# A change to a kernel

A Trainium2 kernel in Tile. Each change is traced through the code before it is run; then its result is given, and at the end why.

## The inputs

From the reference program:

~~~python
kernel_name = 'mk_pixart_seq_d1_seqx_r2_67aa4b'
~~~

The reference program's inputs, by name, type and shape:

~~~text
x: float32 [16, 1024, 512]
ctx_1024: float32 [16, 64, 512]
cond_1024: float32 [16, 512]
L0_xcond_Wq: float32 [512, 512]
L0_xcond_bq: float32 [512]
L0_xcond_Wkv: float32 [512, 1024]
L0_xcond_bkv: float32 [1024]
L0_xcond_Wp: float32 [512, 512]
L0_xcond_bp: float32 [512]
L0_xcond_Wss_q: float32 [512, 1024]
L0_xcond_bss_q: float32 [1024]
L0_xcond_Wss_kv: float32 [512, 1024]
L0_xcond_bss_kv: float32 [1024]
~~~

## The kernel

This version passes the check below.

~~~python
import math
from contextlib import ExitStack
import concourse.bass as bass
import concourse.tile as tile
from concourse import mybir
from concourse._compat import with_exitstack
from concourse.masks import make_identity
F32 = mybir.dt.float32
AF = mybir.ActivationFunctionType
ALU = mybir.AluOpType
AX = mybir.AxisListType
PSUM = bass.MemoryType.PSUM
P = 128
EPS = 1e-5
@with_exitstack
def cross_attention_block(
    ctx: ExitStack,
    tc: tile.TileContext,
    x: bass.AP,
    context: bass.AP,
    cond: bass.AP,
    w_q: bass.AP,
    b_q: bass.AP,
    w_kv: bass.AP,
    b_kv: bass.AP,
    w_p: bass.AP,
    b_p: bass.AP,
    w_ss_q: bass.AP,
    b_ss_q: bass.AP,
    w_ss_kv: bass.AP,
    b_ss_kv: bass.AP,
    out: bass.AP,
):
    nc = tc.nc
    B, LQ, H = x.shape
    LKV = context.shape[1]
    NH = 16
    DH = H // NH
    NC = H // P
    HPC = P // DH
    TB = 512
    NT = TB // P
    BPB = LQ // TB
    NB = B * BPB
    NJ = TB // 32
    HK = LKV // 2
    SCALE = 1.0 / math.sqrt(DH)
    assert H == 512 and 2 * LKV == P and BPB == 2 and NC == 4 and HPC == 4 and B == 16
    const = ctx.enter_context(tc.tile_pool(name="const", bufs=1))
    xpool = ctx.enter_context(tc.tile_pool(name="xpool", bufs=2))
    hpool = ctx.enter_context(tc.tile_pool(name="hpool", bufs=1))
    qpool = ctx.enter_context(tc.tile_pool(name="qpool", bufs=2))
    big = ctx.enter_context(tc.tile_pool(name="big", bufs=1))
    rpool = ctx.enter_context(tc.tile_pool(name="rpool", bufs=1))
    opool = ctx.enter_context(tc.tile_pool(name="opool", bufs=1))
    kvpool = ctx.enter_context(tc.tile_pool(name="kvpool", bufs=1))
    dram = ctx.enter_context(tc.tile_pool(name="dram", bufs=2, space=bass.MemoryType.DRAM))
    small = ctx.enter_context(tc.tile_pool(name="small", bufs=3))
    ps_s = ctx.enter_context(tc.tile_pool(name="ps_s", bufs=2, space=PSUM))
    ps_m = ctx.enter_context(tc.tile_pool(name="ps_m", bufs=1, space=PSUM))
    ctx.enter_context(tc.manual_schedule())
    nc.scalar.preload_act_table_set("natural_log_exp_and_others")
    ring = [0, 1, 2, 3]
    def bank(name, k=None):
        if k is None:
            k = ring.pop(0)
            ring.append(k)
        return ps_m.tile([P, TB], F32, tag=f"mm{k}", name=name)
    early = opool.tile([P, NC, TB], F32, tag="ot", name="early").rearrange("p c n -> p (c n)")
    room = [0]
    def early_tile(p, n):
        room[0] += n
        return early[:p, room[0] - n : room[0]]
    c_sb = early_tile(B, H)
    nc.sync.dma_start(c_sb, cond)
    ctx_tiles, x_tiles, r_tiles = {}, {}, {}
    def load_context(b):
        t = kvpool.tile([P, H], F32, tag="ctx", name=f"ctx_{b}")
        nc.sync.dma_start(t, context[b : b + 2].rearrange("b k h -> (b k) h"))
        ctx_tiles[b] = t
    def rows_of(a, i):
        b, s = divmod(i, BPB)
        return a[b, s * TB : (s + 1) * TB, :].rearrange("(t p) h -> p t h", p=P)
    def load_x(i):
        t = xpool.tile([P, NT, H], F32, tag="r" if i == 3 else "x", name=f"x_{i}")
        nc.sync.dma_start(t, rows_of(x, i))
        x_tiles[i] = t
    def load_residual(i):
        tag = "r" if i < NB - 1 else "x"
        r = xpool.tile([P, NT, H], F32, tag=tag, name=f"r_{i}")
        nc.sync.dma_start(r, rows_of(x, i))
        r_tiles[i] = r
    w_ss = {}
    def load_scale_shift(name, w):
        for j in range(2):
            t = big.tile([P, NC, H], F32, tag=f"big{len(w_ss)}", name=f"wss_{name}_{j}")
            nc.sync.dma_start(t, w[:, j * H : (j + 1) * H].rearrange("(c p) o -> p c o", p=P))
            w_ss[name, j] = t
    load_x(0)
    NBR = 6 * NC
    brow = early_tile(NBR, P)
    at = 0
    for src, n in ((b_ss_q, 2 * NC), (b_ss_kv, 2 * NC), (b_q, NC), (b_kv[0:H], NC)):
        nc.sync.dma_start(brow[at : at + n, :], src.rearrange("(r f) -> r f", f=P))
        at += n
    load_scale_shift("q", w_ss_q)
    w_q_sb = const.tile([P, NC, H], F32, name="w_q_sb")
    nc.sync.dma_start(w_q_sb, w_q.rearrange("(c p) o -> p c o", p=P))
    load_context(0)
    load_x(1)
    load_scale_shift("kv", w_ss_kv)
    w_kv_sb = const.tile([P, NC, 2 * H], F32, name="w_kv_sb")
    nc.sync.dma_start(w_kv_sb, w_kv.rearrange("(c p) o -> p c o", p=P))
    b_v_sb = const.tile([P, P], F32, name="b_v_sb")
    def load_value_bias():
        for c in range(NC):
            b = b_kv[H + c * P : H + (c + 1) * P].rearrange("(o h) -> o h", o=1)
            nc.sync.dma_start(b_v_sb[c * 32 : (c + 1) * 32, :], b.to_broadcast([32, P]))
    b_p_sb = const.tile([P, H], F32, name="b_p_sb")
    w_p_sb = const.tile([P, NC, H], F32, name="w_p_sb")
    def load_projection_bias():
        nc.sync.dma_start(b_p_sb, b_p.rearrange("(o h) -> o h", o=1).to_broadcast([P, H]))
    def load_projection():
        nc.sync.dma_start(w_p_sb, w_p.rearrange("(c p) o -> p c o", p=P))
    ident = const.tile([P, P], F32, name="ident")
    make_identity(nc, ident)
    eps_sb = const.tile([P, 1], F32, name="eps_sb")
    nc.vector.memset(eps_sb, EPS)
    ln_half = const.tile([P, 1], F32, name="ln_half")
    nc.vector.memset(ln_half, -math.log(2.0))
    BW = 32
    silu_t = early_tile(P, NC * BW).rearrange("p (c b) -> p c b", c=NC)
    nc.vector.memset(silu_t, 0.0)
    pc = bank("pc")
    for c in range(NC):
        nc.tensor.transpose(
            pc[:, c * B : (c + 1) * B], c_sb[:, c * P : (c + 1) * P], ident[:B, :B]
        )
    pcv = pc[:, : NC * B].rearrange("p (c b) -> p c b", c=NC)
    den = early_tile(P, NC * B).rearrange("p (c b) -> p c b", c=NC)
    nc.scalar.activation(den, pcv, AF.Exp, scale=-1.0)
    nc.vector.tensor_scalar_add(den, den, 1.0)
    nc.vector.reciprocal(den, den)
    nc.vector.tensor_tensor(silu_t[:, :, :B], pcv, den, ALU.mult)
    bias_t = const.tile([P, NBR], F32, name="bias_t")
    bq_t = bias_t[:, 4 * NC : 5 * NC]
    bk_t = bias_t[:, 5 * NC : 6 * NC]
    def biases():
        pb = bank("pb")
        nc.tensor.transpose(pb[:, :NBR], brow, ident[:NBR, :NBR])
        nc.vector.tensor_copy(bias_t, pb[:, :NBR])
    ss, ssr = {}, {}
    def scale_shift_rows(name, h):
        pss = bank(f"pss_{name}_{h}")
        for c in range(NC):
            for p in range(NC):
                nc.tensor.matmul(
                    pss[32 * p : 32 * p + 32, :P],
                    lhsT=silu_t[:, c, :],
                    rhs=w_ss[name, h][:, c, p * P : (p + 1) * P],
                    start=(c == 0),
                    stop=(c == NC - 1),
                )
        ssr[name, h] = early_tile(P, P)
        nc.vector.tensor_copy(ssr[name, h], pss[:, :P])
    def scale_shift(name, off, h):
        pst = bank(f"pst_{name}_{h}")
        nc.tensor.transpose(pst[:, :P], ssr.pop((name, h)), ident)
        if h == 0:
            ss[name] = const.tile([P, 2 * NC, BW], F32, name=f"ss_{name}")
        at = h * NC
        t = ss[name][:, at : at + NC, :]
        nc.vector.tensor_tensor(
            t,
            pst[:, :P].rearrange("f (p b) -> f p b", p=NC),
            bias_t[:, off + at : off + at + NC].unsqueeze(2).to_broadcast([P, NC, BW]),
            ALU.add,
        )
        if h == 0:
            nc.vector.tensor_scalar_add(t, t, 1.0)
    def row_stats(mv, r):
        bs = small.tile([P, 6], F32, tag="bs", name="bs")
        nc.vector.bn_stats(bs, r)
        nc.vector.bn_aggr(mv, bs)
    def rstd_of(mv, n, tag, apart):
        most = NT + 1 if tag == "q" else 1
        rstd = small.tile([P, 2, most], F32, tag=f"rstd{tag}", name=f"rstd{tag}")
        work = small.tile([P, 4, most], F32, tag=f"work{tag}", name=f"work{tag}")
        whole, rstd, work = rstd, rstd[:, :, :n], work[:, :, :n]
        half, w, ve, minus = (work[:, k, :] for k in range(4))
        mean, var = mv[:, :, 0], mv[:, :, 1]
        nc.scalar.activation(half, var, AF.Ln, bias=eps_sb)
        nc.scalar.activation(half, half, AF.Exp, scale=-0.5, bias=ln_half)
        if apart:
            nc.scalar.activation(w, half, AF.Square, scale=2.0)
            nc.scalar.activation(ve, var, AF.Identity, bias=eps_sb)
            nc.scalar.mul(minus, mean, -1.0)
            nc.gpsimd.tensor_tensor(w, ve, w, ALU.mult)
            nc.gpsimd.tensor_scalar(w, w, -1.0, 3.0, ALU.mult, ALU.add)
            nc.gpsimd.tensor_tensor(rstd[:, 0, :], w, half, ALU.mult)
            nc.gpsimd.tensor_tensor(rstd[:, 1, :], rstd[:, 0, :], minus, ALU.mult)
        else:
            tt = nc.vector.scalar_tensor_tensor
            tt(w, half, -4.0, half, ALU.mult, ALU.mult)
            tt(w, var, EPS, w, ALU.add, ALU.mult)
            tt(rstd[:, 0, :], w, 3.0, half, ALU.add, ALU.mult)
            tt(rstd[:, 1, :], rstd[:, 0, :], -1.0, mean, ALU.mult, ALU.mult)
        return whole
    q_mv, q_rstd, kv_rstd = {}, {}, {}
    def q_stats(i, ts=range(NT), kvb=None):
        if ts[0] == 0:
            q_mv[i] = small.tile([P, NT + 1, 2], F32, tag="mvq", name=f"mvq_{i}")
        for t in ts:
            row_stats(q_mv[i][:, t, :], x_tiles[i][:, t, :])
        if kvb is not None:
            row_stats(q_mv[i][:, NT, :], ctx_tiles[kvb])
    def q_scale(i, kvb=None):
        n = NT if kvb is None else NT + 1
        q_rstd[i] = rstd_of(q_mv.pop(i)[:, :n, :], n, "q", i > 2)
        if kvb is not None:
            kv_rstd[kvb] = (q_rstd[i], NT)
    kv_mv = {}
    def kv_stats(b):
        kv_mv[b] = small.tile([P, 1, 2], F32, tag="mvk", name=f"mvk_{b}")
        row_stats(kv_mv[b][:, 0, :], ctx_tiles[b])
    def kv_scale(b):
        kv_rstd[b] = (rstd_of(kv_mv.pop(b), 1, "k", b > 0), 0)
    def normalise(dst, src, rstd, j):
        nc.scalar.activation(
            dst, src, AF.Identity, bias=rstd[:, 1, j : j + 1], scale=rstd[:, 0, j : j + 1]
        )
    def hidden(i, ts):
        for t in ts:
            normalise(x_tiles[i][:, t, :], x_tiles[i][:, t, :], q_rstd[i], t)
    def residual(i, ts=range(NT)):
        for t in ts:
            nc.gpsimd.tensor_add(r_tiles[i][:, t, :], r_tiles[i][:, t, :], b_p_sb)
    k_tiles, v_tiles, xk_tiles, hk_tiles = {}, {}, {}, {}
    def context_hidden(b):
        hk = kvpool.tile([P, H], F32, tag="hk", name=f"hk_{b}")
        normalise(hk, ctx_tiles.pop(b), *kv_rstd.pop(b))
        hk_tiles[b] = hk
    def spare(name):
        return ps_s.tile([P, 2, TB], F32, tag="s", name=name)[:, 0, :]
    def context_turned(b, pt):
        hk = hk_tiles.pop(b)
        for c in range(NC):
            nc.tensor.transpose(pt[:, c * P : (c + 1) * P], hk[:, c * P : (c + 1) * P], ident)
        xk_tiles[b] = kvpool.tile([P, NC, P], F32, tag="xk", name=f"xk_{b}")
    pkt_tiles = {}
    def context_scaled(b):
        pkt_tiles[b] = spare(f"pkt_{b}")
        context_turned(b, pkt_tiles[b])
    def by_batch(t):
        return t.rearrange("p c (j k) -> p c j k", j=2)
    def of_batches(b, at):
        t = ss["kv"][:, at : at + NC, b : b + 2]
        return t.unsqueeze(3).to_broadcast([P, NC, 2, LKV])
    def context_scale(b):
        pt = pkt_tiles.pop(b).rearrange("p (c k) -> p c k", c=NC)
        nc.vector.tensor_tensor(by_batch(xk_tiles[b]), by_batch(pt), of_batches(b, 0), ALU.mult)
    def context_shift(b):
        xk = by_batch(xk_tiles[b])
        nc.gpsimd.tensor_tensor(xk, xk, of_batches(b, NC), ALU.add)
    def context_features(b):
        pt = bank(f"pkt_{b}")
        context_turned(b, pt)
        xk = xk_tiles[b]
        sk = ss["kv"]
        for c in range(NC):
            for j in range(2):
                at = c * P + j * LKV
                nc.scalar.activation(
                    xk[:, c, j * LKV : (j + 1) * LKV],
                    pt[:, at : at + LKV],
                    AF.Identity,
                    scale=sk[:, c, b + j : b + j + 1],
                    bias=sk[:, NC + c, b + j : b + j + 1],
                )
    pk_tiles = {}
    def key_products(b, pk):
        xk = xk_tiles[b]
        pk_tiles[b] = pk
        for o in range(NC):
            for c in range(NC):
                nc.tensor.matmul(
                    pk[:, o * P : (o + 1) * P],
                    lhsT=w_kv_sb[:, c, o * P : (o + 1) * P],
                    rhs=xk[:, c, :],
                    start=(c == 0),
                    stop=(c == NC - 1),
                )
    def key_tiles(b):
        pk = pk_tiles.pop(b)
        kt = kvpool.tile([P, NC, P], F32, tag="kt", name=f"kt_{b}", bufs=2)
        nc.vector.tensor_tensor(
            kt,
            pk.rearrange("p (c k) -> p c k", c=NC),
            bk_t.unsqueeze(2).to_broadcast([P, NC, P]),
            ALU.add,
        )
        for j in range(2):
            k_tiles[b + j] = kt[:, :, j * LKV : (j + 1) * LKV]
    pv_tiles = {}
    def keys(b):
        key_products(b, bank(f"pk_{b}"))
        key_tiles(b)
    def value_products(b, pv=None):
        xk = xk_tiles.pop(b)
        pv = bank(f"pv_{b}") if pv is None else pv
        pv = pv.rearrange("p (j z f) -> p j z f", j=2, z=2)
        for j in range(2):
            for z in range(2):
                at = j * LKV + z * HK
                for k in range(NC):
                    for c in range(NC):
                        nc.tensor.matmul(
                            pv[c * 32 : (c + 1) * 32, j, z, :],
                            lhsT=xk[:, k, at : at + HK],
                            rhs=w_kv_sb[:, k, H + c * P : H + (c + 1) * P],
                            start=(k == 0),
                            stop=(k == NC - 1),
                        )
        pv_tiles[b] = pv
    def value_tiles(b):
        pv = pv_tiles.pop(b)
        for j in range(2):
            vt = kvpool.tile([P, 2, P], F32, tag="vt", name=f"vt_{b + j}", bufs=4)
            nc.vector.tensor_tensor(
                vt, pv[:, j], b_v_sb.unsqueeze(1).to_broadcast([P, 2, P]), ALU.add
            )
            v_tiles[b + j] = vt
    xt_tiles, qt_tiles, wq_tiles, ht_tiles = {}, {}, {}, {}
    bqs = const.tile([P, NC, BW], F32, name="bqs")
    bqs_rows = early_tile(P, P)
    def query_bias_rows():
        pbq = bank("pbq")
        for c in range(NC):
            for o in range(NC):
                nc.tensor.matmul(
                    pbq[32 * o : 32 * o + 32, :P],
                    lhsT=ss["q"][:, NC + c, :],
                    rhs=w_q_sb[:, c, o * P : (o + 1) * P],
                    start=(c == 0),
                    stop=(c == NC - 1),
                )
        nc.vector.tensor_copy(bqs_rows, pbq[:, :P])
    def query_bias():
        pbt = bank("pbt")
        nc.tensor.transpose(pbt[:, :P], bqs_rows, ident)
        nc.vector.tensor_tensor(
            bqs,
            pbt[:, :P].rearrange("p (o b) -> p o b", o=NC),
            bq_t.unsqueeze(2).to_broadcast([P, NC, BW]),
            ALU.add,
        )
    def query_weights(b):
        t = qpool.tile([P, NC, H], F32, tag="wq", name=f"wq_{b}")
        if b:
            scale = ss["q"][:, :NC, b : b + 1].to_broadcast([P, NC, H])
            nc.gpsimd.tensor_tensor(t, w_q_sb, scale, ALU.mult)
        else:
            for c in range(NC):
                scale = ss["q"][:, c, b : b + 1]
                if c % 2:
                    nc.vector.tensor_scalar_mul(t[:, c, :], w_q_sb[:, c, :], scale)
                else:
                    nc.scalar.mul(t[:, c, :], w_q_sb[:, c, :], scale)
        wq_tiles[b] = t
    def turn(i, ts):
        if ts[0] == 0:
            pool, tag = (big, "big2") if i == 2 else (hpool, "ht")
            ht_tiles[i] = pool.tile([P, 4, NC, NT, 32], F32, tag=tag, name=f"ht_{i}")
        for t in ts:
            nc.vector.transpose(
                ht_tiles[i][:, :, :, t, :].rearrange("p k c b -> p c k b"),
                x_tiles[i][:, t, :].rearrange("p (c k b) -> p c k b", c=NC, k=4),
            )
        if ts[-1] == NT - 1:
            x_tiles.pop(i)
    def move(i):
        ht = ht_tiles.pop(i)
        xt = qpool.tile([P, 4, NC, NT * 32], F32, tag="xt", name=f"xt_{i}")
        for k in range(4):
            for g in range(4):
                (nc.gpsimd if i in (1, 2, 3, 5) and k % 2 else nc.sync).dma_start(
                    xt[32 * k : 32 * k + 32, g],
                    ht[32 * g : 32 * g + 32, k].rearrange("p c t b -> p c (t b)"),
                )
        xt_tiles[i] = xt
    def first_features(ts):
        if 0 in ts:
            xt_tiles[0] = qpool.tile([P, 4, NC, P], F32, tag="xt", name="xt_0")
        for t in ts:
            pt = bank(f"pxt_{t}")
            for c in range(NC):
                nc.tensor.transpose(
                    pt[:, c * P : (c + 1) * P], x_tiles[0][:, t, c * P : (c + 1) * P], ident
                )
            dst = xt_tiles[0][:, t].rearrange("p c n -> p (c n)")
            if t % 2:
                nc.vector.tensor_copy(dst, pt)
            else:
                nc.scalar.copy(dst, pt)
        if ts[-1] == NT - 1:
            x_tiles.pop(0)
    pq_tiles = {}
    def queries(i, o, later=False):
        xt, b = xt_tiles[i], i // BPB
        w = wq_tiles.get(b, w_q_sb)
        pq = bank(f"pq_{i}_{o}")
        for c in range(NC):
            nc.tensor.matmul(
                pq.rearrange("p (g n) -> p g n", g=4),
                lhsT=w[:, c, o * P : (o + 1) * P],
                rhs=xt[:, :, c, :],
                start=(c == 0),
                stop=(c == NC - 1),
            )
        pq_tiles[i, o] = pq
        if not later:
            queried(i, o)
    def queried(i, o):
        pq, b = pq_tiles.pop((i, o)), i // BPB
        if o == 0:
            tag = "vb" if i == 1 else "qt"
            qt_tiles[i] = qpool.tile([P, NC, TB], F32, tag=tag, name=f"qt_{i}", bufs=1)
        dst = qt_tiles[i][:, o, :]
        if i > 0:
            dst = dst.rearrange("p (t g b) -> p g t b", t=NT, g=4)
            pq = pq.rearrange("p (g t b) -> p g t b", g=4, t=NT)
        bias = bqs[:, o, b : b + 1] if b in wq_tiles else bq_t[:, o : o + 1]
        nc.scalar.activation(dst, pq, AF.Identity, bias=bias)
    def scale_features(i, cs=range(NC)):
        xt, b = xt_tiles[i], i // BPB
        for c in cs:
            nc.scalar.activation(
                xt[:, :, c, :],
                xt[:, :, c, :],
                AF.Identity,
                scale=ss["q"][:, c, b : b + 1],
                bias=ss["q"][:, NC + c, b : b + 1],
            )
    HO, HT, HC = H // 2, TB // 2, NC // 2
    sums_of = {}
    def query_half(m, k):
        return w_q_sb[:, k * HC : (k + 1) * HC, m * HO : (m + 1) * HO]
    def query_weight_sums():
        t = qpool.tile([P, 4, HC, HO], F32, tag="wq", name="wq_sums")
        sums_of["wq"] = t
        tt = nc.gpsimd.tensor_tensor
        tt(t[:, 0], query_half(1, 0), query_half(1, 1), ALU.add)
        tt(t[:, 1], t[:, 0], query_half(0, 0), ALU.subtract)
        tt(t[:, 2], query_half(0, 0), query_half(1, 0), ALU.subtract)
        tt(t[:, 3], query_half(0, 1), t[:, 1], ALU.subtract)
    def feature_half(i, k, n):
        return xt_tiles[i][:, 2 * n : 2 * n + 2, k * HC : (k + 1) * HC, :]
    def feature_sums(i):
        if "xt" not in sums_of:
            sums_of["xt"] = qpool.tile([P, 4, 2, HC, P], F32, tag="wq", name="xt_sums")
        t = sums_of["xt"]
        tt = nc.gpsimd.tensor_tensor
        b12 = feature_half(i, 0, 1)
        tt(t[:, 0], feature_half(i, 1, 1), b12, ALU.subtract)
        tt(b12, b12, feature_half(i, 0, 0), ALU.subtract)
        tt(t[:, 1], feature_half(i, 1, 1), b12, ALU.subtract)
        tt(t[:, 2], feature_half(i, 1, 0), t[:, 1], ALU.subtract)
    qa = {}
    def query_product(i, n):
        w, t = sums_of["wq"], sums_of["xt"]
        a, x = {
            1: (query_half(0, 0), feature_half(i, 0, 0)),
            2: (query_half(0, 1), feature_half(i, 1, 0)),
            3: (w[:, 3], feature_half(i, 1, 1)),
            4: (query_half(1, 1), t[:, 2]),
            5: (w[:, 0], feature_half(i, 0, 1)),
            6: (w[:, 1], t[:, 1]),
            7: (w[:, 2], t[:, 0]),
        }[n]
        k = 0 if n in (1, 6, 5, 3) else 1
        new = n in (1, 7)
        if new:
            qa[k] = bank(f"pq_{i}_{n}", k)
        for m in range(2):
            for c in range(HC):
                nc.tensor.matmul(
                    qa[k][:, m * HT : (m + 1) * HT].rearrange("p (g n) -> p g n", g=2),
                    lhsT=a[:, c, m * P : (m + 1) * P],
                    rhs=x[:, :, c, :],
                    start=new and m == 0 and c == 0,
                    stop=c == HC - 1,
                    skip_group_check=True,
                )
    def query_seed(i):
        qa[1] = bank(f"pq_{i}_2", 1)
        nc.scalar.copy(qa[1], qa[0])
    def query_places(i, n, k, m):
        pq = qa[k][:, m % 2 * HT : (m % 2 + 1) * HT]
        dst = qt_tiles[i][:, m, :].rearrange("p (t g b) -> p g t b", t=NT, g=4)
        return (
            pq.rearrange("p (g t b) -> p g t b", g=2, t=NT),
            dst[:, 2 * n : 2 * n + 2],
        )
    def query_out(i, n):
        k, m, h = {2: (1, 0, 0), 6: (0, 1, 0), 7: (1, 1, 1), 3: (0, 0, 1)}[n]
        if n == 2:
            qt_tiles[i] = qpool.tile([P, NC, TB], F32, tag="qt", name=f"qt_{i}", bufs=1)
        for o in (2 * m, 2 * m + 1):
            src, dst = query_places(i, h, k, o)
            nc.scalar.activation(dst, src, AF.Identity, bias=bq_t[:, o : o + 1])
    def query_added(i, n):
        k, h = {5: (0, 1), 4: (1, 0)}[n]
        for o in (2, 3):
            src, dst = query_places(i, h, k, o)
            nc.vector.tensor_tensor(dst, src, dst, ALU.add)
    s_tiles, m_tiles = {}, {}
    def scores(i, z, crossed=False):
        kt, qt = k_tiles[i // BPB], qt_tiles[i]
        pss = [ps_s.tile([P, 2, TB], F32, tag="s", name=f"ps_{i}_{z}_{e}") for e in range(2)]
        for r in range(HPC):
            rows = slice(32 * r, 32 * r + 32)
            for c in range(NC):
                nc.tensor.matmul(
                    pss[r // 2][32 * c : 32 * c + 32, r % 2, :],
                    lhsT=kt[rows, c, z * HK : (z + 1) * HK],
                    rhs=qt[rows, c, :],
                    start=True,
                    stop=True,
                )
        if z == 0:
            m_tiles[i] = small.tile([P, 2, HPC, NJ], F32, tag="m2", name=f"m2_{i}")
        s_sb = big.tile([P, HPC, TB], F32, tag=f"big{i % 2 * 2 + z}", name=f"s_{i}_{z}")
        def maximum(e):
            nc.vector.tensor_reduce(
                m_tiles[i][:, z, 2 * e : 2 * e + 2, :],
                pss[e].rearrange("p r (j a) -> p r j a", a=32),
                AX.X,
                ALU.max,
                apply_transpose=True,
            )
        def copied(e):
            nc.scalar.copy(s_sb[:, 2 * e : 2 * e + 2, :], pss[e])
        for step in (
            ((maximum, 0), (copied, 1), (maximum, 1), (copied, 0))
            if crossed
            else ((maximum, 0), (copied, 0), (maximum, 1), (copied, 1))
        ):
            step[0](step[1])
        s_tiles[i, z] = s_sb
    def both(dst, src, op):
        nc.vector.tensor_reduce(dst, src.rearrange("p z r j -> p (r j) z"), AX.X, op)
    def spread(i, src, name, other=False):
        if other:
            t = qpool.tile([P, 4, NC, NT * 32], F32, tag="xt", name=name)
            t = t.rearrange("p g c n -> p (g c n)")
        else:
            t = rpool.tile([P, HPC * TB], F32, tag="spread", name=name)
        nc.vector.transpose(t, src.unsqueeze(2).to_broadcast([P, HPC * NJ, 32]))
        return t.rearrange("p (r q) -> p r q", r=HPC)
    mb_tiles = {}
    def maxima(i):
        m = small.tile([P, HPC * NJ], F32, tag="m", name=f"m_{i}")
        both(m, m_tiles.pop(i), ALU.max)
        mb_tiles[i] = spread(i, m, f"mb_{i}", other=i == NB - 1)
    def subtract(i, eng=nc.gpsimd, zs=(0, 1)):
        for z in zs:
            eng.tensor_tensor(s_tiles[i, z], s_tiles[i, z], mb_tiles[i], ALU.subtract)
    l_tiles = {}
    def weights(i, z):
        p = s_tiles[i, z]
        nc.scalar.activation(p, p, AF.Exp, scale=SCALE)
    def sums(i, z):
        if z == 0:
            l_tiles[i] = small.tile([P, 2, HPC, NJ], F32, tag="l2", name=f"l2_{i}")
        nc.vector.tensor_reduce(
            l_tiles[i][:, z],
            s_tiles[i, z].rearrange("p r (j a) -> p r j a", a=32),
            AX.X,
            ALU.add,
            apply_transpose=True,
        )
    vb_tiles = {}
    def inverse(i):
        v = small.tile([P, HPC * NJ], F32, tag="v", name=f"v_{i}")
        both(v, l_tiles.pop(i), ALU.add)
        nc.vector.reciprocal(v, v)
        vb_tiles[i] = spread(i, v, f"vb_{i}", other=i == NB - 1)
    def divide(i, eng=nc.gpsimd):
        vb = vb_tiles.pop(i)
        for z in range(2):
            eng.tensor_tensor(s_tiles[i, z], s_tiles[i, z], vb, ALU.mult)
    sum_tiles, lt_tiles, vt_rows = {}, {}, {}
    def total(i):
        if i == 0:
            t = opool.tile([P, HPC, TB], F32, tag="ot", name="sum_0")
        else:
            t = big.tile([P, HPC, TB], F32, tag=f"big{(i + 1) % 2 * 2}", name=f"sum_{i}")
        nc.gpsimd.tensor_tensor(t, s_tiles[i, 0], s_tiles[i, 1], ALU.add)
        sum_tiles[i] = t
    def row_total(i):
        lt_tiles[i] = small.tile([P, HPC, NJ], F32, tag="lt", name=f"lt_{i}")
        nc.vector.tensor_reduce(
            lt_tiles[i],
            sum_tiles.pop(i).rearrange("p r (j a) -> p r j a", a=32),
            AX.X,
            ALU.add,
            apply_transpose=True,
        )
    def halves_total(i):
        lt_tiles[i] = small.tile([P, HPC, NJ], F32, tag="lt", name=f"lt_{i}")
        both(lt_tiles[i].rearrange("p r j -> p (r j)"), l_tiles.pop(i), ALU.add)
    def inverse_rows(i):
        lt = lt_tiles.pop(i)
        nc.vector.reciprocal(lt, lt)
        v = small.tile([P, NC, NJ], F32, tag="vr", name=f"vr_{i}")
        d = dram.tile([NC, 32, HPC, NJ], F32, tag="lt", name=f"ltd_{i}")
        nc.sync.dma_start(d.rearrange("c a r j -> (c a) r j"), lt)
        for r in range(HPC):
            nc.sync.dma_start(v[32 * r : 32 * r + 32], d[:, :, r, :].rearrange("c a j -> a c j"))
        vt_rows[i] = v
    def spread_rows(i):
        v = vt_rows.pop(i).rearrange("p c j -> p (c j)")
        t = qpool.tile([P, NC, TB], F32, tag="vb", name=f"vb_{i}", bufs=1)
        nc.vector.transpose(
            t.rearrange("p c q -> p (c q)"), v.unsqueeze(2).to_broadcast([P, NC * NJ, 32])
        )
        vb_tiles[i] = t
    def divided(i):
        vb = vb_tiles.pop(i)
        ot_tiles[i] = opool.tile([P, NC, TB], F32, tag="ot", name=f"ot_{i}")
        for e in range(2):
            cs = slice(2 * e, 2 * e + 2)
            nc.vector.tensor_tensor(ot_tiles[i][:, cs, :], po_tiles[i][e], vb[:, cs, :], ALU.mult)
    po_tiles, ot_tiles = {}, {}
    def mix(i, apart=True):
        vt = v_tiles[i // BPB]
        if apart:
            pairs = [ps_s.tile([P, 2, TB], F32, tag="s", name=f"po_{i}_{e}") for e in range(2)]
            po = [pairs[c // 2][:, c % 2, :] for c in range(NC)]
            po_tiles[i] = pairs
        else:
            po = [bank(f"po_{i}_{c}") for c in range(NC)]
            po_tiles[i] = po
        for z in range(2):
            p = s_tiles.pop((i, z))
            for c in range(NC):
                rows = slice(32 * c, 32 * c + 32)
                for r in range(HPC):
                    nc.tensor.matmul(
                        po[c][32 * r : 32 * r + 32, :],
                        lhsT=vt[rows, z, 32 * r : 32 * r + 32],
                        rhs=p[rows, r, :],
                        start=(z == 0),
                        stop=(z == 1),
                    )
    def mixed(i, es=(0, 1)):
        if es[0] == 0:
            if i == NB - 2:
                ot = hpool.tile([P, 4, NC, NT, 32], F32, tag="ht", name=f"ot_{i}")
                ot_tiles[i] = ot.rearrange("p k c t b -> p k (c t b)")
            else:
                ot_tiles[i] = opool.tile([P, NC, TB], F32, tag="ot", name=f"ot_{i}")
        n = NC // len(po_tiles[i])
        for e in es:
            for c in range(2 * e, 2 * e + 2, n):
                dst = ot_tiles[i][:, c : c + n, :] if n > 1 else ot_tiles[i][:, c, :]
                nc.scalar.copy(dst, po_tiles[i][c // n])
    pp_tiles = {}
    def project(i, t, later=False):
        pp = bank(f"pp_{i}_{t}")
        for c in range(NC):
            nc.tensor.matmul(
                pp,
                lhsT=ot_tiles[i][:, c, t * P : (t + 1) * P],
                rhs=w_p_sb[:, c, :],
                start=(c == 0),
                stop=(c == NC - 1),
            )
        pp_tiles[i, t] = pp
        if not later:
            projected(i, t)
    def projected(i, t):
        r = r_tiles[i]
        nc.vector.tensor_add(r[:, t, :], pp_tiles.pop((i, t)), r[:, t, :])
        nc.sync.dma_start(rows_of(out, i)[:, t, :], r[:, t, :])
        if t == NT - 1:
            r_tiles.pop(i)
    WT = const.tile([P, 4, HC, HO], F32, name="WT")
    def half_weights(k, o):
        return w_p_sb[:, k * HC : (k + 1) * HC, o * HO : (o + 1) * HO]
    def weight_sums():
        tt = nc.gpsimd.tensor_tensor
        tt(WT[:, 0], half_weights(0, 1), half_weights(1, 1), ALU.add)
        tt(WT[:, 1], WT[:, 0], half_weights(0, 0), ALU.subtract)
        tt(WT[:, 2], half_weights(0, 0), half_weights(0, 1), ALU.subtract)
        tt(WT[:, 3], half_weights(1, 0), WT[:, 1], ALU.subtract)
        tt(b_diff, b_second, b_first, ALU.subtract)
    b_first, b_second = b_p_sb[:, :HO], b_p_sb[:, HO:]
    b_diff = const.tile([P, HO], F32, name="b_diff")
    acc = {}
    def biased(i, k):
        acc[k] = bank(f"pp_{i}_{k}", k)
        b = b_first if k == 2 else b_diff
        b = b.unsqueeze(1).to_broadcast([P, 2, HO])
        nc.scalar.copy(acc[k].rearrange("p (t h) -> p t h", t=2), b)
    s1_tiles, s2_tiles = {}, {}
    def half_rows(i, m, k):
        return ot_tiles[i][:, k * HC : (k + 1) * HC, m * HT : (m + 1) * HT]
    def row_sums(i, n):
        tt = nc.gpsimd.tensor_tensor
        if n == 0:
            s1_tiles[i] = opool.tile([P, HC, HT], F32, tag="s1", name=f"s1_{i}")
            tt(s1_tiles[i], half_rows(i, 1, 0), half_rows(i, 0, 0), ALU.subtract)
            tt(half_rows(i, 1, 0), half_rows(i, 1, 1), half_rows(i, 1, 0), ALU.subtract)
        else:
            s2_tiles[i] = opool.tile([P, HC, HT], F32, tag="s2", name=f"s2_{i}")
            tt(s2_tiles[i], half_rows(i, 1, 1), s1_tiles[i], ALU.subtract)
            tt(half_rows(i, 0, 1), half_rows(i, 0, 1), s2_tiles[i], ALU.subtract)
    def product(i, n):
        rows, cols = {
            1: (lambda: half_rows(i, 0, 0), half_weights(0, 0)),
            2: (lambda: half_rows(i, 0, 1), half_weights(1, 0)),
            3: (lambda: half_rows(i, 1, 1), WT[:, 3]),
            4: (lambda: half_rows(i, 0, 1), half_weights(1, 1)),
            5: (lambda: s1_tiles.pop(i), WT[:, 0]),
            6: (lambda: s2_tiles.pop(i), WT[:, 1]),
            7: (lambda: half_rows(i, 1, 0), WT[:, 2]),
        }[n]
        rows = rows()
        k = 2 if n in (1, 6, 5, 3) else 3
        if n == 2:
            acc[k] = bank(f"pp_{i}_{n}", k)
        for t in range(2):
            for c in range(HC):
                nc.tensor.matmul(
                    acc[k][:, t * HO : (t + 1) * HO],
                    lhsT=rows[:, c, t * P : (t + 1) * P],
                    rhs=cols[:, c, :],
                    start=n == 2 and t == 0 and c == 0,
                    stop=c == HC - 1,
                    skip_group_check=True,
                )
    def added(i, n):
        m, o = {1: (0, 0), 2: (0, 0), 6: (0, 1), 7: (1, 1), 5: (1, 1), 4: (0, 1), 3: (1, 0)}[n]
        r = r_tiles[i][:, 2 * m : 2 * m + 2, o * HO : (o + 1) * HO]
        k = 2 if n in (1, 6, 5, 3) else 3
        nc.vector.tensor_add(r, acc[k].rearrange("p (t h) -> p t h", t=2), r)
        if n in (3, 4):
            nc.sync.dma_start(
                rows_of(out, i)[:, 2 * m : 2 * m + 2, :], r_tiles[i][:, 2 * m : 2 * m + 2, :]
            )
        if n == 3:
            r_tiles.pop(i)
    q_stats(0)
    q_scale(0)
    hidden(0, range(NT))
    biases()
    scale_shift_rows("q", 0)
    first_features((0, 1))
    scale_shift("q", 0, 0)
    scale_shift_rows("q", 1)
    first_features((2,))
    scale_shift("q", 0, 1)
    first_features((3,))
    query_weights(0)
    query_bias_rows()
    load_x(2)
    load_value_bias()
    kv_stats(0)
    kv_scale(0)
    queries(0, 0, later=True)
    context_hidden(0)
    query_bias()
    queried(0, 0)
    q_stats(1)
    q_scale(1)
    hidden(1, (0, 1))
    queries(0, 1)
    hidden(1, (2, 3))
    for h in range(2):
        scale_shift_rows("kv", h)
    turn(1, range(NT))
    move(1)
    load_x(3)
    load_projection()
    load_projection_bias()
    queries(0, 2)
    for h in range(2):
        scale_shift("kv", 2 * NC, h)
    context_features(0)
    q_stats(2)
    q_scale(2)
    queries(0, 3)
    keys(0)
    hidden(2, range(NT))
    turn(2, range(NT))
    move(2)
    query_weights(1)
    load_x(4)
    load_residual(0)
    load_context(2)
    value_products(0)
    value_tiles(0)
    scores(0, 0, crossed=True)
    q_stats(3)
    queries(1, 0)
    q_scale(3)
    scores(0, 1)
    maxima(0)
    subtract(0, nc.vector)
    queries(1, 1)
    hidden(3, range(NT))
    weight_sums()
    queries(1, 2)
    weights(0, 0)
    turn(3, range(NT))
    queries(1, 3)
    weights(0, 1)
    total(0)
    move(3)
    ring[:] = [0, 1]
    scores(1, 0, crossed=True)
    queries(2, 0)
    row_total(0)
    inverse_rows(0)
    load_x(5)
    load_residual(1)
    scores(1, 1)
    maxima(1)
    subtract(1)
    queries(2, 1)
    queries(2, 2)
    biased(0, 2)
    mix(0)
    spread_rows(0)
    divided(0)
    queries(2, 3)
    weights(1, 0)
    queries(3, 0, later=True)
    row_sums(0, 0)
    q_stats(4, (0, 1))
    sums(1, 0)
    q_stats(4, (2, 3), kvb=2)
    weights(1, 1)
    product(0, 1)
    added(0, 1)
    product(0, 2)
    row_sums(0, 1)
    q_scale(4, kvb=2)
    query_weight_sums()
    scores(2, 0, crossed=True)
    added(0, 2)
    biased(0, 3)
    queries(3, 1, later=True)
    scores(2, 1)
    queried(3, 0)
    queried(3, 1)
    hidden(4, range(NT))
    maxima(2)
    subtract(2)
    product(0, 7)
    added(0, 7)
    product(0, 6)
    added(0, 6)
    queries(3, 2)
    sums(1, 1)
    halves_total(1)
    inverse_rows(1)
    product(0, 5)
    added(0, 5)
    turn(4, range(NT))
    move(4)
    load_x(6)
    product(0, 4)
    added(0, 4)
    product(0, 3)
    added(0, 3)
    load_residual(2)
    weights(2, 0)
    biased(1, 2)
    weights(2, 1)
    total(2)
    mix(1)
    spread_rows(1)
    divided(1)
    context_hidden(2)
    queries(3, 3)
    q_stats(5)
    q_scale(5)
    row_sums(1, 0)
    context_features(2)
    product(1, 1)
    added(1, 1)
    product(1, 2)
    added(1, 2)
    row_sums(1, 1)
    biased(1, 3)
    row_total(2)
    inverse_rows(2)
    scale_features(4)
    scores(3, 0, crossed=True)
    feature_sums(4)
    product(1, 7)
    product(1, 6)
    added(1, 7)
    added(1, 6)
    scores(3, 1)
    maxima(3)
    subtract(3)
    query_product(4, 1)
    query_seed(4)
    hidden(5, (0, 1, 2))
    product(1, 5)
    added(1, 5)
    query_product(4, 2)
    query_out(4, 2)
    product(1, 4)
    product(1, 3)
    hidden(5, (3,))
    spread_rows(2)
    q_stats(6, (0, 1))
    added(1, 4)
    added(1, 3)
    biased(2, 2)
    load_residual(3)
    mix(2)
    q_stats(6, (2, 3))
    divided(2)
    turn(5, range(NT))
    load_x(7)
    q_scale(6)
    row_sums(2, 0)
    move(5)
    query_product(4, 6)
    weights(3, 0)
    query_out(4, 6)
    product(2, 1)
    added(2, 1)
    product(2, 2)
    added(2, 2)
    weights(3, 1)
    total(3)
    query_product(4, 7)
    query_out(4, 7)
    biased(2, 3)
    row_sums(2, 1)
    key_products(2, spare("pk_2"))
    hidden(6, range(NT))
    query_product(4, 5)
    query_added(4, 5)
    key_tiles(2)
    query_product(4, 4)
    query_added(4, 4)
    row_total(3)
    inverse_rows(3)
    scale_features(5)
    turn(6, range(NT))
    load_x(8)
    value_products(2, spare("pv_2"))
    value_tiles(2)
    query_product(4, 3)
    query_out(4, 3)
    feature_sums(5)
    product(2, 7)
    q_stats(7)
    move(6)
    q_scale(7)
    for i in range(4, NB - 2):
        a, b, n, f = i - 1, i - 2, i + 1, i + 2
        kvb = i // 4 * 2 + 2
        kv = i % 4 if kvb < B else None
        if kv == 0:
            load_context(kvb)
        scores(i, 0, crossed=True)
        product(b, 6)
        added(b, 6)
        query_product(n, 1)
        query_seed(n)
        added(b, 7)
        scores(i, 1)
        product(b, 5)
        added(b, 5)
        maxima(i)
        subtract(i)
        product(b, 4)
        if i + 3 < NB:
            hidden(i + 3, (0, 1, 2))
        query_product(n, 2)
        query_out(n, 2)
        product(b, 3)
        spread_rows(a)
        if i + 3 < NB:
            hidden(i + 3, (3,))
        added(b, 4)
        added(b, 3)
        biased(a, 2)
        load_residual(i)
        mix(a)
        divided(a)
        row_sums(a, 0)
        query_product(n, 6)
        weights(i, 0)
        query_out(n, 6)
        if kv == 1:
            context_hidden(kvb)
        scale_features(f, (0, 1))
        product(a, 1)
        if i + 4 < NB:
            q_stats(i + 4, (0,))
        added(a, 1)
        product(a, 2)
        if i + 4 < NB:
            q_stats(i + 4, (1,))
        added(a, 2)
        weights(i, 1)
        total(i)
        query_product(n, 7)
        query_out(n, 7)
        biased(a, 3)
        scale_features(f, (2, 3))
        row_sums(a, 1)
        if kv == 1:
            context_scaled(kvb)
        if kv == 2:
            key_products(kvb, spare(f"pk_{kvb}"))
        if kv == 3:
            value_products(kvb, spare(f"pv_{kvb}"))
        if i + 3 < NB:
            turn(i + 3, range(NT))
        if i + 5 < NB:
            load_x(i + 5)
        elif i == NB - 3:
            load_residual(NB - 1)
        query_product(n, 5)
        query_added(n, 5)
        if i + 4 < NB:
            q_stats(i + 4, (2,))
        if kv == 1:
            context_scale(kvb)
        if kv == 2:
            key_tiles(kvb)
        if kv == 3:
            value_tiles(kvb)
        query_product(n, 4)
        query_added(n, 4)
        if i + 4 < NB:
            q_stats(i + 4, (3,), kvb=kvb if kv == 0 else None)
        query_product(n, 3)
        query_out(n, 3)
        if f < NB - 1:
            feature_sums(f)
        else:
            residual(i)
        product(a, 7)
        row_total(i)
        inverse_rows(i)
        if i + 3 < NB:
            move(i + 3)
        if i + 4 < NB:
            q_scale(i + 4, kvb=kvb if kv == 0 else None)
        if kv == 1:
            context_shift(kvb)
    y, z = NB - 2, NB - 1
    residual(z)
    scores(y, 0, crossed=True)
    product(y - 2, 6)
    added(y - 2, 6)
    added(y - 2, 7)
    scores(y, 1)
    product(y - 2, 5)
    added(y - 2, 5)
    maxima(y)
    subtract(y, nc.vector)
    queries(z, 0)
    product(y - 2, 4)
    product(y - 2, 3)
    spread_rows(y - 1)
    added(y - 2, 4)
    added(y - 2, 3)
    ring[:] = [1, 2, 3, 0]
    load_residual(y)
    mix(y - 1)
    divided(y - 1)
    weights(y, 0)
    queries(z, 1)
    sums(y, 0)
    weights(y, 1)
    residual(y)
    queries(z, 2)
    sums(y, 1)
    queries(z, 3)
    inverse(y)
    divide(y)
    scores(z, 0)
    project(y - 1, 0)
    scores(z, 1)
    maxima(z)
    project(y - 1, 1)
    subtract(z, nc.vector)
    project(y - 1, 2, later=True)
    mix(y)
    weights(z, 0)
    mixed(y, (0,))
    weights(z, 1)
    mixed(y, (1,))
    sums(z, 0)
    projected(y - 1, 2)
    sums(z, 1)
    inverse(z)
    divide(z, nc.vector)
    project(y - 1, 3)
    project(y, 0)
    project(y, 1)
    project(y, 2)
    mix(z)
    mixed(z)
    project(y, 3)
    for t in range(NT):
        project(z, t)
_INS = [
    "x",
    "ctx_1024",
    "cond_1024",
    "L0_xcond_Wq",
    "L0_xcond_bq",
    "L0_xcond_Wkv",
    "L0_xcond_bkv",
    "L0_xcond_Wp",
    "L0_xcond_bp",
    "L0_xcond_Wss_q",
    "L0_xcond_bss_q",
    "L0_xcond_Wss_kv",
    "L0_xcond_bss_kv",
]
_OUTS = [((16, 1024, 512), "float32")]
def kernel(**inputs):
    import numpy as _np
    import concourse.bacc as _bacc
    import concourse.tile as _tile
    from concourse import mybir as _mybir
    from concourse.bass_utils import run_bass_kernel_spmd as _run
    nc = _bacc.Bacc("TRN2", target_bir_lowering=False, num_devices=1)
    arrays, args = {}, []
    for name in _INS:
        a = _np.ascontiguousarray(inputs[name])
        arrays[f"in_{name}_dram"] = a
        args.append(nc.dram_tensor(f"in_{name}_dram", a.shape, _mybir.dt.from_np(a.dtype), kind="ExternalInput").ap())
    for i, (shape, dtype) in enumerate(_OUTS):
        dt = _mybir.dt.from_np(_np.dtype(dtype))
        args.append(nc.dram_tensor(f"out_{i}_dram", shape, dt, kind="ExternalOutput").ap())
    with _tile.TileContext(nc) as tc:
        cross_attention_block(tc, *args)
    r = _run(nc, [arrays], core_ids=[0])
    return r.results[0]["out_0_dram"]
~~~

## The check

Each version is built for the chip and then run in the instruction-level simulator with its race detector on. The run must end, and the outputs must be finite and agree with the reference within bounds. A version can fail by a data race, a semaphore race, a deadlock, NaN or inf, wrong values, a read of memory that it has not written, or a refusal by the build. The simulator fills memory that was never written with NaN and refuses most reads of bytes that still belong to an earlier tile. Tile gives a tile its slot at its first write; tiles of one tag take their slots in the order in which the code first writes them, while other ready work may be reordered; a deadlock over slots is found when the kernel is built.

## Change 1, to the kernel above

~~~diff
--- before.py
+++ after.py
@@ -82,20 +82,20 @@
         b, s = divmod(i, BPB)
         return a[b, s * TB : (s + 1) * TB, :].rearrange("(t p) h -> p t h", p=P)
     def load_x(i):
-        t = xpool.tile([P, NT, H], F32, tag="r" if i == 3 else "x", name=f"x_{i}")
-        nc.sync.dma_start(t, rows_of(x, i))
-        x_tiles[i] = t
+        x_tile = xpool.tile([P, NT, H], F32, tag="r" if i == 3 else "x", name=f"x_{i}")
+        for ts in [slice(t, t + 1) for t in range(NT)] if i == 0 else [slice(0, NT)]:
+            nc.sync.dma_start(x_tile[:, ts, :], rows_of(x, i)[:, ts, :])
+        x_tiles[i] = x_tile
     def load_residual(i):
         tag = "r" if i < NB - 1 else "x"
         r = xpool.tile([P, NT, H], F32, tag=tag, name=f"r_{i}")
         nc.sync.dma_start(r, rows_of(x, i))
         r_tiles[i] = r
     w_ss = {}
-    def load_scale_shift(name, w):
-        for j in range(2):
-            t = big.tile([P, NC, H], F32, tag=f"big{len(w_ss)}", name=f"wss_{name}_{j}")
-            nc.sync.dma_start(t, w[:, j * H : (j + 1) * H].rearrange("(c p) o -> p c o", p=P))
-            w_ss[name, j] = t
+    def load_scale_shift(name, w, j):
+        t = big.tile([P, NC, H], F32, tag=f"big{len(w_ss)}", name=f"wss_{name}_{j}")
+        nc.sync.dma_start(t, w[:, j * H : (j + 1) * H].rearrange("(c p) o -> p c o", p=P))
+        w_ss[name, j] = t
     load_x(0)
     NBR = 6 * NC
     brow = early_tile(NBR, P)
@@ -103,14 +103,18 @@
     for src, n in ((b_ss_q, 2 * NC), (b_ss_kv, 2 * NC), (b_q, NC), (b_kv[0:H], NC)):
         nc.sync.dma_start(brow[at : at + n, :], src.rearrange("(r f) -> r f", f=P))
         at += n
-    load_scale_shift("q", w_ss_q)
+    load_scale_shift("q", w_ss_q, 0)
     w_q_sb = const.tile([P, NC, H], F32, name="w_q_sb")
     nc.sync.dma_start(w_q_sb, w_q.rearrange("(c p) o -> p c o", p=P))
+    load_scale_shift("q", w_ss_q, 1)
     load_context(0)
     load_x(1)
-    load_scale_shift("kv", w_ss_kv)
+    for j in range(2):
+        load_scale_shift("kv", w_ss_kv, j)
     w_kv_sb = const.tile([P, NC, 2 * H], F32, name="w_kv_sb")
-    nc.sync.dma_start(w_kv_sb, w_kv.rearrange("(c p) o -> p c o", p=P))
+    for j in range(2):
+        half = slice(j * H, (j + 1) * H)
+        nc.sync.dma_start(w_kv_sb[:, :, half], w_kv[:, half].rearrange("(c p) o -> p c o", p=P))
     b_v_sb = const.tile([P, P], F32, name="b_v_sb")
     def load_value_bias():
         for c in range(NC):
@@ -753,30 +757,31 @@
             r_tiles.pop(i)
     q_stats(0)
     q_scale(0)
-    hidden(0, range(NT))
     biases()
+    hidden(0, (0, 1))
     scale_shift_rows("q", 0)
-    first_features((0, 1))
+    first_features((0,))
     scale_shift("q", 0, 0)
+    hidden(0, (2, 3))
+    first_features((1,))
+    query_weights(0)
+    first_features((2, 3))
+    queries(0, 0, later=True)
     scale_shift_rows("q", 1)
-    first_features((2,))
     scale_shift("q", 0, 1)
-    first_features((3,))
-    query_weights(0)
-    query_bias_rows()
     load_x(2)
     load_value_bias()
     kv_stats(0)
     kv_scale(0)
-    queries(0, 0, later=True)
     context_hidden(0)
+    queries(0, 1, later=True)
+    query_bias_rows()
+    q_stats(1)
+    q_scale(1)
     query_bias()
     queried(0, 0)
-    q_stats(1)
-    q_scale(1)
-    hidden(1, (0, 1))
-    queries(0, 1)
-    hidden(1, (2, 3))
+    queried(0, 1)
+    hidden(1, range(NT))
     for h in range(2):
         scale_shift_rows("kv", h)
     turn(1, range(NT))
@@ -869,13 +874,12 @@
     product(0, 5)
     added(0, 5)
     turn(4, range(NT))
-    move(4)
-    load_x(6)
     product(0, 4)
     added(0, 4)
     product(0, 3)
     added(0, 3)
-    load_residual(2)
+    move(4)
+    load_x(6)
     weights(2, 0)
     biased(1, 2)
     weights(2, 1)
@@ -885,9 +889,9 @@
     divided(1)
     context_hidden(2)
     queries(3, 3)
+    row_sums(1, 0)
     q_stats(5)
     q_scale(5)
-    row_sums(1, 0)
     context_features(2)
     product(1, 1)
     added(1, 1)
@@ -897,8 +901,9 @@
     biased(1, 3)
     row_total(2)
     inverse_rows(2)
+    load_residual(2)
+    scores(3, 0, crossed=True)
     scale_features(4)
-    scores(3, 0, crossed=True)
     feature_sums(4)
     product(1, 7)
     product(1, 6)
@@ -922,7 +927,6 @@
     added(1, 4)
     added(1, 3)
     biased(2, 2)
-    load_residual(3)
     mix(2)
     q_stats(6, (2, 3))
     divided(2)
@@ -938,8 +942,12 @@
     added(2, 1)
     product(2, 2)
     added(2, 2)
+    load_residual(3)
+    q_stats(7)
     weights(3, 1)
     total(3)
+    row_total(3)
+    inverse_rows(3)
     query_product(4, 7)
     query_out(4, 7)
     biased(2, 3)
@@ -951,8 +959,6 @@
     key_tiles(2)
     query_product(4, 4)
     query_added(4, 4)
-    row_total(3)
-    inverse_rows(3)
     scale_features(5)
     turn(6, range(NT))
     load_x(8)
@@ -962,7 +968,6 @@
     query_out(4, 3)
     feature_sums(5)
     product(2, 7)
-    q_stats(7)
     move(6)
     q_scale(7)
     for i in range(4, NB - 2):
~~~

### Trace

1. The hunks, in order.
 - `load_x`: x_0 arrives by four DMAs of one row group each. Tag and pool unchanged.
 - `load_scale_shift` takes `j`. Tags `big0`..`big3`.
 - Load order: `w_q` now sits between the two "q" scale-shift loads. `w_kv_sb` arrives in two column halves.
 - Opening sequence: `hidden(0)` is split; `first_features`, `query_weights(0)`, `queries(0, 0)`, `scale_shift_rows("q", 1)`, `query_bias_rows` and `queries(0, 1, later=True)` are reordered. This touches PSUM tags `mm0`..`mm3` through `ring`.
 - `move(4)` and `load_x(6)` go later (`xt`, `x`).
 - `row_sums(1, 0)` goes ahead of `q_stats(5)`. `load_residual(2)` goes later (`r`). `scores(3, 0)` goes ahead of `scale_features(4)`.
 - `load_residual(3)` goes later. `q_stats(7)`, `row_total(3)` and `inverse_rows(3)` go earlier (`mvq`, `lt`, `vr`, DRAM `lt`).

2. Split loads. With i == 0 the slices are 0:1, 1:2, 2:3, 3:4, so all four groups of `x_tile` are written; otherwise 0:4. Each side of the DMA is [128, 1 or 4, 512]. The two `w_kv_sb` halves are columns 0:512 and 512:1024, so all 1024 are covered. For the tags, `len(w_ss)` is 0, 1, 2, 3 at the four calls, as the names need: q0, q1, kv0, kv1. Nothing is left unwritten.

3. Reads in the opening sequence. Does `first_features` see normalised rows? `hidden(0, (0, 1))` precedes t = 0 and `hidden(0, (2, 3))` precedes t = 2, 3; t = 1 is covered by the first. `0 in ts` allocates `xt_0` on the first call, and `ts[-1] == NT - 1` pops x_0 on the `(2, 3)` call. `query_weights(0)` reads `ss["q"][:, c, 0:1]` with c < 4, the h = 0 half, written by `scale_shift("q", 0, 0)` before it. `query_bias_rows` reads `ss["q"][:, NC + c, :]`, the h = 1 half, written by `scale_shift("q", 0, 1)` before it. The data order holds.

4. Banks in the opening sequence. `bank` does `k = ring.pop(0)` then `ring.append(k)`, starting from [0, 1, 2, 3], and each `mm{k}` has `bufs=1`. One call is made per `pc`, `pb`, `pss`, `pst`, `pxt_t`, `pq`, `pbq`, `pbt`. In the new order:
 - `pc` 0, `pb` 1, `pss_q_0` 2, `pxt_0` 3
 - `pst_q_0` 0, `pxt_1` 1, `pxt_2` 2, `pxt_3` 3
 - `pq_0_0` 0, `pss_q_1` 1, `pst_q_1` 2, `pq_0_1` 3
 - `pbq` 0, `pbt` 1
 `kv_stats`, `kv_scale` and `context_hidden` stand in between and call no `bank`; `query_weights` calls none either.

5. Is each slot free at its next first write? `pst_q_0` on mm0 follows the last read of `pc`, `nc.vector.tensor_tensor(silu_t[:, :, :B], pcv, den, ALU.mult)`. `pxt_1` follows the copy of `pb`; `pxt_2` follows the copy of `pss_q_0`; `pxt_3` follows the copy of `pxt_0`. `pq_0_0` follows the add that reads `pst_q_0`. `pss_q_1`, `pst_q_1` and `pq_0_1` follow the copies of `pxt_1`, `pxt_2` and `pxt_3`. All eight readers stand earlier in the code and need nothing later.

6. The ninth reuse is `pbq` on mm0, whose previous holder is `pq_0_0`. Is `pq_0_0` read before `pbq` is first written? It was made with `later=True`, so `if not later: queried(i, o)` is skipped and the tile stays in `pq_tiles`. Its only reader is `nc.scalar.activation(dst, pq, AF.Identity, bias=bias)` in `queried(0, 0)`, which stands after `query_bias_rows()` and `query_bias()`. So mm0 cannot be released until that activation has run.

7. Can that activation run without `pbq`? In `queried`, `bias = bqs[:, o, b : b + 1] if b in wq_tiles else ...`. `query_weights(0)` has set `wq_tiles[0]`, so the bias is `bqs[:, 0, 0:1]`. `bqs` is written in `query_bias` from `pbt`; `pbt` is the transpose of `bqs_rows`; `bqs_rows` is `nc.vector.tensor_copy(bqs_rows, pbq[:, :P])`. So `queried(0, 0)` needs `pbq`, and `pbq` needs the slot that only `queried(0, 0)` gives back.

8. Does the former order avoid this by the same count? There: `pc` 0, `pb` 1, `pss_q_0` 2, `pxt_0` 3, `pxt_1` 0, `pst_q_0` 1, `pss_q_1` 2, `pxt_2` 3, `pst_q_1` 0, `pxt_3` 1, `pbq` 2, `pq_0_0` 3, `pbt` 0. `pbq` took mm2 before `pq_0_0` took mm3, and `pbt` followed on mm0, so no held tile stood in the way. The count agrees with a passing kernel, and the cycle belongs to the new order. Could reordering of ready work break it? No: neither end is ever ready, and tiles of tag mm0 are first written in code order. Nor could the slot pass early to `pbq` with wrong data, since `pq_0_0` still has an accessor outstanding.

9. `x` and `r` slots. Tag `x` takes x_0, x_1, x_2, x_4, x_5, x_6; x_6 needs x_4, last read by `turn(4)`, which precedes `load_x(6)`. Tag `r` takes x_3, r_0, r_1, r_2, r_3: r_2 needs r_0, finished at `added(0, 3)`, and r_3 needs r_1, finished at `added(1, 3)`. Both stand earlier. The first uses, `added(2, 1)` and those of group 3 in the loop, come after the loads. These moves close.

10. The later stage moves. `q_stats(7)` reads x_7, loaded after `turn(5)` and before it; mvq_7 takes a third-back slot, that of mvq_4, used up in `q_scale(4, kvb=2)`. `row_total(3)` directly follows `total(3)`, which writes sum_3 in `big0`; the previous holder s_2_0 ended in `mix(2)`. `inverse_rows(3)` keeps the order of `ltd_2`, `ltd_3`. `scores(3, 0)` ahead of `scale_features(4)` shares no tile with it. `row_sums(1, 0)` reads `ot_1`, written by `divided(1)` before it. No fault here.

11. Weighing. The only fault found is the cycle on mm0: `pbq` waits for the release of `pq_0_0`, whose reader waits for `bqs`, which comes from `pbq`. It does not depend on timing and arises near the start of the kernel, before any output. Since a deadlock over slots is found when the kernel is built, the forecast is a deadlock reported by the build.

Verdict before the run: it deadlocks (chance of passing: 2 in 100).

### Result

The version deadlocked.

~~~text
DeadlockException: Deadlock detected!
Tile pbq_279 (needed by I-280, InstMatmult from kernel.py::344) is waiting for a slot of tag 'mm0' of pool 'ps_m' (bufs=1); all of that tag's slots are held by pq_0_0_228.
If the tiles on a line above must be live at the same time, raise bufs= for their tag or give some of them another tag.
  line 1156, in kernel: with _tile.TileContext(nc) as tc:
~~~

## Trying a fix

Steps 6 and 7 found this: `pbq_279` is the tile wanting 'mm0' of 'ps_m' (bufs=1), its matmult I-280 needing the slot, and `pq_0_0_228` is the holder. The repair must give `pbq` and `pbt` banks free of held query tiles: 1 and 2.

~~~diff
--- before.py
+++ after.py
@@ -339,5 +339,5 @@
     bqs_rows = early_tile(P, P)
     def query_bias_rows():
-        pbq = bank("pbq")
+        pbq = bank("pbq", 1)
         for c in range(NC):
             for o in range(NC):
@@ -351,5 +351,5 @@
         nc.vector.tensor_copy(bqs_rows, pbq[:, :P])
     def query_bias():
-        pbt = bank("pbt")
+        pbt = bank("pbt", 2)
         nc.tensor.transpose(pbt[:, :P], bqs_rows, ident)
         nc.vector.tensor_tensor(
~~~

`pbq` follows only `pss_q_1` on mm1 and `pbt` only `pst_q_1` on mm2, both read earlier, while `pq_0_0` and `pq_0_1` keep mm0 and mm3. The ring then stands at [0, 1, 2, 3]; `pss_kv_0`, `pss_kv_1`, `pq_0_2` and `pst_kv_0` take those banks after their holders' readers. The risk is a later fault among the moved loads, hidden so far by the build's stop; the slot counts show none. Chance of passing: 91 in 100.

The patched version passed the check.

The pass confirms that with both pins the build completes and the values agree; neither line was tested alone, and the patched version was not run on a chip. The patch cures the circular wait, keeps every reordering and gives up only these tiles' rotation. "must give" is too strong: the free `ps_s` slots would serve through `spare`. "follows only" is false: mm1 earlier held `pb` and `pxt_1`, mm2 `pss_q_0` and `pxt_2`.

## Why change 1 failed

The rule that decides the case is that a tile keeps its slot until its last access; `bufs=1` in `ps_m` leaves each `mm` tag a single slot. Before the change, `query_bias_rows()` stood ahead of `queries(0, 0, later=True)`, and `query_bias()` then drew mm0, whose `pst_q_1` was already read. By count both pins are needed: with the first alone, `pbt` would be next on mm0 (not run).

On a chip. The build stops while the instructions are being ordered, so no program exists and nothing reaches a chip.

The trace in hindsight. The trace's forecast was right. Steps 6 and 7 decided it, and the message names the tile pair and the tag that step 6 gives. Recounted, step 4's thirteen calls up to `pbq` agree, and so do step 8's former order and step 5's eight earlier reuses. The build stopped before it could bear on steps 2, 9 and 10. The patched version leaves the lines that they cover in place and passes, which agrees with them.

To carry over. When a change moves the first write or the last read of a tile taken from a rotating set of one-slot tags, or of a tile that its reader depends on, replay the rotation up to that reader and check that, after the held tile, no tile the reader depends on lands on the held tag.
